# A change to a kernel

A Trainium2 kernel in raw Bass. Each change is traced through the code before it is run; then its result is given, and at the end why.

## The inputs

From the reference program:

~~~python
kernel_name = 'mk_decoder_preln_d1_seqx_r4_f2b62f'
~~~

The reference program's inputs, by name, type and shape:

~~~text
x: float32 [16, 128, 512]
ctx_2048: float32 [16, 128, 512]
mask_BxS2_ik0: int32 [16, 128]
L0_attn_time_maa_x: float32 [1, 1, 512]
L0_attn_time_maa_w: float32 [1, 1, 512]
L0_attn_time_maa_k: float32 [1, 1, 512]
L0_attn_time_maa_v: float32 [1, 1, 512]
L0_attn_time_maa_r: float32 [1, 1, 512]
L0_attn_time_maa_g: float32 [1, 1, 512]
L0_attn_time_maa_w1: float32 [512, 160]
L0_attn_time_maa_w2: float32 [5, 32, 512]
L0_attn_time_decay: float32 [1, 1, 512]
L0_attn_time_decay_w1: float32 [512, 64]
L0_attn_time_decay_w2: float32 [64, 512]
L0_attn_time_faaaa: float32 [8, 64]
L0_attn_W_r: float32 [512, 512]
L0_attn_W_k: float32 [512, 512]
L0_attn_W_v: float32 [512, 512]
L0_attn_W_g: float32 [512, 512]
L0_attn_W_o: float32 [512, 512]
L0_attn_ln_gamma: float32 [512]
L0_attn_ln_beta: float32 [512]
L0_xattn_Wq: float32 [512, 512]
L0_xattn_bq: float32 [512]
L0_xattn_Wk: float32 [512, 512]
L0_xattn_bk: float32 [512]
L0_xattn_Wv: float32 [512, 512]
L0_xattn_bv: float32 [512]
L0_xattn_Wo: float32 [512, 512]
L0_xattn_bo: float32 [512]
L0_xattn_ln_gamma: float32 [512]
L0_xattn_ln_beta: float32 [512]
L0_xattn_residual_scale: float32 []
L0_ffn_w1: float32 [2048, 512]
L0_ffn_b1: float32 [2048]
L0_ffn_w2: float32 [512, 2048]
L0_ffn_b2: float32 [512]
~~~

## The kernel

This version passes the check below. Parts that the changes do not touch are left out, as marked.

~~~python
from contextlib import ExitStack
import numpy as np
import concourse.bass as bass
from concourse import mybir
F32 = mybir.dt.float32
F32R = mybir.dt.float32r
BF16 = mybir.dt.bfloat16
I32 = mybir.dt.int32
I16 = mybir.dt.int16
ALU = mybir.AluOpType
ACT = mybir.ActivationFunctionType
AX_X = mybir.AxisListType.X
B, T, C = 16, 128, 512
P = 128
# ... lines 15 to 30 left out
def reached(item, first):
    return not isinstance(item, int) or item >= first
def wide(ap, shape):
    return ap.to_broadcast(shape)
# ... lines 35 to 49 left out
def rwkv_parts(nc, a, x_out, persist, space, psum, ctx, late, semaphores):
    sb = space.put
    def sem(name):
        semaphores.append(ctx.enter_context(nc.semaphore("r_" + name)))
        return semaphores[-1]
# ... lines 55 to 63 left out
    S = sb("S", [P, NC, 2 * T])
    y = sb("y", [P, 2, C])
    half = {"r": (sb("xrh", [P, NC, 2 * T], F32R), sb("xrl", [P, NC, 2 * T], F32R))}
    W = {n: (sb(f"W{n}h", [P, NC, C], F32R), sb(f"W{n}l", [P, NC, C], F32R)) for n in "okrvg"}
# ... lines 68 to 100 left out
    raw_g = space.over("raw_g", [P, NC, C], F32, "S")
    X0, X1 = psum["X0"], psum["X1"]
    X2, L = (psum["S"][:, n:n + 2, :].rearrange("p j c -> p (j c)") for n in (0, 2))
# ... lines 104 to 180 left out
    weights_v = {n: a["W" + n].rearrange("(k p) c -> p k c", p=P) for n in "kgvro"}
# ... lines 182 to 188 left out
    w2_pieces = ((PY[:, :, :].rearrange("p k t -> p (k t)"), 0, 2),
                 (y[:, :, :].rearrange("p b c -> p (b c)"), 2, 4),
                 (S[:, :, :].rearrange("p k t -> p (k t)"), 4, 5))
# ... lines 192 to 317 left out
    def scalar(act, x, ffn):
        def split_weight(n):
# ... lines 320 to 322 left out
            act.activation(W[n][0][:, :, :], chunks(stage[n]), ACT.Copy).then_inc(wsplit_hi, 1)
# ... lines 324 to 327 left out
        def stack_rows(j, at):
            act.activation(stack[at:at + D_MIX, j, :], a4[D_MIX * j:D_MIX * j + D_MIX, :], ACT.Copy).then_inc(stacked, 1)
# ... lines 330 to 347 left out
        def stack_last(p):
            act.wait_ge(a_tanh, 5 * (p + 1))
            for at in (0, 2 * D_MIX):
                act.activation(stack[at:at + D_MIX, 4, :], a5[0:D_MIX, :], ACT.Copy).then_inc(g_stacked, 1)
        def hi(p, j):
# ... lines 353 to 359 left out
            act.activation(half[n][0][:, :, :], xf[(j + 1) % 2][:, :, :], ACT.Copy).then_inc(hi_ready, 1)
        def accept_wide(r, i):
            act.wait_ge(level_half, 2 * (STEPS * r + i + 1))
            if i == STEPS - 1:
                for b in range(2):
                    act.activation(across[:, :, b, :, :], last_level_ps()[half_rows(b), :, :, :], ACT.Copy).then_inc(A_wide, 1)
# ... lines 366 to 368 left out
            for side in range(2):
# ... lines 370 to 372 left out
                act.activation(out, got, ACT.Copy).then_inc(A_wide, 1)
        def step(n, p, q, r):
            first = p == 0
            f, s_, t_ = p is not None, q is not None, r is not None
            if t_:
                act.wait_ge(bonus_turned, r + 1)
                act.activation(turned_bonus[:, :], X0[:, C:C + 2 * T], ACT.Copy).then_inc(bonus_out, 1)
# ... lines 380 to 388 left out
            if f:
# ... lines 390 to 394 left out
                act.activation(xn_now(), X1[:, :].rearrange("p (g t) -> p g t", t=T), ACT.Copy).then_inc(xnT_ready, 1)
                if first:
                    act.wait_ge(w2_in, 3 * 16)
                    for raw, j0, j1 in w2_pieces:
                        act.activation(w2s[:, j0:j1, :].rearrange("d j c -> d (j c)"), raw[0:MIX_ROWS, 0:C * (j1 - j0)], ACT.Copy).then_inc(w2_hi, 1)
# ... lines 400 to 402 left out
            if s_:
# ... lines 404 to 409 left out
                act.activation(K[:, q % 2, :], X0[:, :], ACT.Copy).then_inc(k_ready, 1)
# ... lines 411 to 424 left out
            if s_:
# ... lines 426 to 428 left out
                act.activation(R[:, :, :].rearrange("p g t -> p (g t)"), X1[:, :], ACT.Copy).then_inc(r_ready, 1)
# ... lines 430 to 438 left out
            if t_:
# ... lines 440 to 443 left out
                act.activation(y[:, :, :].rearrange("p b c -> p (b c)"), X2[:, :], ACT.Copy).then_inc(y_ready, 1)
# ... lines 445 to 469 left out
            if s_:
# ... lines 471 to 473 left out
                act.activation(V[:, :, :].rearrange("p b c -> p (b c)"), X0[:, :], ACT.Copy).then_inc(v_ready, 1)
# ... lines 475 to 485 left out
            if t_:
# ... lines 487 to 490 left out
                act.activation(half["r"][0][:, :, :], z, ACT.Copy).then_inc(zh_ready, 1)
            if f:
                hi(p, 2)
            if s_:
# ... lines 495 to 497 left out
                act.activation(S[:, :, :].rearrange("p k t -> p (k t)"), X0[:, :], ACT.Tanh, scale=0.5).then_inc(g_tanh, 1)
# ... lines 499 to 516 left out
    def tensor(pe, x, ffn):
        def turn(out, in_):
            return pe.transpose(out, in_, ident[:, :])
        def mix(p, j, ps):
# ... lines 521 to 536 left out
            for k in range(NC):
                mm = pe.matmul(ps[:, 2 * T * k:2 * T * (k + 1)], w2s[:, at, P * k:P * k + P], stack[:, at, :], start=True, stop=True)
            mm.then_inc(m_done, 1)
        def channel_major(n, ps, m):
            xh, xl = half[n]
            for k in range(NC):
                mm = product(pe, ps[:, 2 * T * m:2 * T * (m + 1)],
                             (W[n][0][:, k, P * m:P * m + P], W[n][1][:, k, P * m:P * m + P]),
                             (xh[:, k, :], xl[:, k, :]), k == 0, k == NC - 1)
            return mm
        def token_major(n, xs, ps, b):
            xh, xl = xs
            for k in range(NC):
                mm = product(pe, ps[:, C * b:C * b + C],
                             (xh[:, k, T * b:T * b + T], xl[:, k, T * b:T * b + T]),
                             (W[n][0][:, k, :], W[n][1][:, k, :]), k == 0, k == NC - 1)
# ... lines 553 to 572 left out
        def level(r, i):
# ... lines 574 to 585 left out
            ps = level_ps(i)
            for part in range(2):
# ... lines 588 to 590 left out
                for k in range(NC // 2 * part, NC // 2 * (part + 1)):
                    for b in range(2):
# ... lines 593 to 598 left out
                        for side in range(2):
                            for par in range(2):
                                at = T * g + HALF * side
                                mm = pe.matmul(ps[half_rows(side), par, b, k, :], K[head_rows(par), r % 2, at:at + HALF],
# ... lines 603 to 795 left out
    def vector(dve, x, ffn):
        def absorb(column):
            dve.memset(spare[:, column:column + 1], 0.0)
        def split_weight(n):
            dve.wait_ge(wsplit_hi, split_order.index(n) + 1)
            dve.tensor_tensor(W[n][1][:, :, :], chunks(stage[n]), W[n][0][:, :, :].bitcast(F32), ALU.subtract).then_inc(wsplit_lo, 1)
        def norm(n):
# ... lines 803 to 810 left out
            dve.tensor_scalar(vef[:, :], mvf[:, :, 1], EPS_LN, None, ALU.add).then_inc(var_eps, 1)
# ... lines 812 to 817 left out
        def maa_x(p):
# ... lines 819 to 823 left out
            for k in range(NC):
                dve.scalar_tensor_tensor(
                    xf[0][:, k, :].rearrange("p (b t) -> p b t", b=2), xx[:, k, :].rearrange("p (b t) -> p b t", b=2),
                    maa[:, k:k + 1], xnT[:, k, :, 1:T + 1], ALU.mult, ALU.add).then_inc(xxx_ready, 1)
        def mix(p, j):
# ... lines 829 to 839 left out
            ps = (X0, X0, X0, X1, X1)[j]
            dve.tensor_tensor(xf[(j + 1) % 2][:, :, :].rearrange("p k t -> p (k t)"), ps[:, :],
                              xx[:, :, :].rearrange("p k t -> p (k t)"), ALU.mult).then_inc(mix_ready, 1)
        def xf_sum(p, j):
            dve.wait_ge(mix_ready, 5 * p + j + 1)
            out = xf[(j + 1) % 2]
            dve.tensor_tensor(eights(out), eights(out), xn_now(), ALU.add).then_inc(xf_ready, 1)
# ... lines 847 to 850 left out
        def accept(i):
            m = LEVELS[i]
            if i == 0:
                out = within.rearrange("p a b k (n two) -> p (a b k) n two", two=2)[:, :, :, 1]
                got = level_ps(i).rearrange("p a b k n -> p (a b k) n")
                dve.tensor_tensor(out, got, wide(masks[:, 0, :].bitcast(F32).unsqueeze(1), [P, 4 * NC, HALF // 2]), ALU.mult).then_inc(A_part, 1)
# ... lines 857 to 859 left out
            mask = wide(masks[:, i, :].rearrange("p (n m) -> p n m", m=m).unsqueeze(1), [P, 4 * NC, HALF // 2 // m, m])
            dve.copy_predicated(out, mask, got).then_inc(A_part, 1)
        def level(r, i):
            m = LEVELS[i]
            for part in range(2):
# ... lines 865 to 876 left out
                dve.tensor_tensor(right, right, wide(decay.unsqueeze(2), right.shape), ALU.mult).then_inc(R_up, 1)
                left = K[:, r % 2, NC * T * part:NC * T * (part + 1)].rearrange("p (n two m) -> p n two m", two=2, m=m)[:, :, 0, :]
                late = level_D(i, 1)[:, count * part:count * (part + 1)]
                dve.tensor_tensor(left, left, wide(late.unsqueeze(2), left.shape), ALU.mult).then_inc(K_up, 1)
# ... lines 881 to 892 left out
        def place_bonus(r):
# ... lines 894 to 897 left out
            dve.copy_predicated(within.rearrange("p a b k t -> p (a b k) t"), wide(diagonal.unsqueeze(1), shape),
                                wide(dg.unsqueeze(2), shape)).then_inc(diag_ready, 1)
# ... lines 900 to 912 left out
        def y_stats(r):
            dve.wait_ge(y_squared, r + 1)
            dve.tensor_reduce(sm[:, 0, :], ysq.rearrange("p b (h n) -> p (b h) n", n=N), AX_X, ALU.add).then_inc(y_sums, 1)
            dve.wait_ge(y_sums, r + 1)
            dve.tensor_scalar(sm[:, 1, :], sm[:, 0, :], 1.0 / N, EPS_WKV, ALU.mult, ALU.add).then_inc(y_var, 1)
        def y_scale(r):
            dve.wait_ge(y_rstd, r + 1)
            dve.wait_ge(y_ready, r + 1)
            dve.tensor_tensor(by_head(y), by_head(y), wide(sm[:, 2, :].unsqueeze(2), heads), ALU.mult).then_inc(y_scaled, 1)
        def z_gate(r):
            dve.wait_ge(z_affine, NC * (r + 1))
            dve.wait_ge(g_ready, r + 1)
            dve.tensor_tensor(z, z, S[:, :, :], ALU.mult).then_inc(z_gated, 1)
        def center_v():
            per_head = stage["v"].rearrange("p (g n) -> p g n", n=N)
            dve.wait_ge(wload["v"], 16)
            dve.tensor_reduce(vmean, per_head, AX_X, ALU.add).then_inc(v_sums, 1)
# ... lines 930 to 932 left out
            dve.tensor_tensor(per_head, per_head, wide(vmean.unsqueeze(2), [P, NC * H, N]), ALU.subtract).then_inc(v_centered, 1)
# ... lines 934 to 940 left out
        def step(n, p, q, r):
# ... lines 942 to 965 left out
            if f:
                maa_x(p)
                if first:
# ... lines 969 to 973 left out
                    dve.tensor_scalar(stack[3 * D_MIX:MIX_ROWS, :, :].rearrange("d j t -> d (j t)"),
                                      wide(ident[3 * D_MIX:MIX_ROWS, 0:1], [2, 5 * 2 * T]), 0.0, 1.0, ALU.mult, ALU.add).then_inc(ones_ready, 1)
# ... lines 976 to 1042 left out
            if s_:
                dve.wait_ge(g_tanh, q + 1)
                flat = S[:, :, :].rearrange("p k t -> p (k t)")
                dve.scalar_tensor_tensor(flat, flat, 1.0, X0[:, :], ALU.add, ALU.mult).then_inc(g_ready, 1)
# ... lines 1047 to 1057 left out
            if t_:
# ... lines 1059 to 1061 left out
                dve.tensor_tensor(flat, flat, X2[:, :], ALU.add).then_inc(x1_ready, 1)
# ... lines 1063 to 1069 left out
def cross_parts(nc, a, x_out, persist, space, psum, ctx, semaphores):
# ... lines 1071 to 1073 left out
    def sem(name):
        semaphores.append(ctx.enter_context(nc.semaphore("c_" + name)))
        return semaphores[-1]
    W = {n: (over(f"X{n}h", [P, NC, C], F32R, f"W{m}h"), over(f"X{n}l", [P, NC, C], F32R, f"W{m}l")) for n, m in zip("qkvo", "krvg")}
# ... lines 1078 to 1081 left out
    brow = over("brow", [P, C], F32, "stack")
# ... lines 1083 to 1085 left out
    ones2 = over("ones2", [P, T], F32R, "stack", 4 * (2 * C + P))
    lnb = over("lnb", [P, C], F32, "a4")
    bias2 = over("bias2", [P, C], F32R, "xx")
    ct = over("ct", [P, NC, 2 * T], F32, "xnT")
    xt = over("cxt", [P, 2, C], F32, "xt")
    Q = over("Q", [P, NC, 2 * T], F32, "w1")
    xs = (over("cxh", [P, NC, 2 * T], F32R, "xkh"), over("cxl", [P, NC, 2 * T], F32R, "xkl"))
    cs = (over("cch", [P, NC, 2 * T], F32R, "xvh"), over("ccl", [P, NC, 2 * T], F32R, "xvl"))
    K = over("Kx", [P, NC, 2 * T], F32, "xgh")
    V = over("Vx", [P, 2, C], F32, "xgl")
    wq = over("wq", [P, PAIRS, FF], BF16, "R")
    o = over("o", [P, NC, 2, T], F32, "R", 8 * FF * 2)
    rec = over("rec", [P, 2, C], F32, "R", 9 * FF * 2)
    d = over("d", [P, 2, C], F32, "y")
    os_ = (over("coh", [P, NC, 2 * T], F32R, "xrh"), over("col", [P, NC, 2 * T], F32R, "xrl"))
    wch = over("cwch", [P, FF], F32, "Woh")
    xr = over("cxr", [P, 2, C], F32, "Wol")
    below = over("below", [P, FF], BF16, "Wol", 4 * 2 * C)
    bq = sb("bq", [P, NC])
    bk = sb("bk", [P, NC])
    rs = sb("rs", [P, 1])
    rs2 = sb("rs2", [P, 1])
    keep = sb("keep", [P, B], I32)
    upper = sb("upper", [P, B])
    wsum = sb("wsum", [P, 2])
    cspare = sb("cspare", [P, 2])
    ones_head = sb("ones_head", [P, XD])
    stf = sb("cstf", [P, 2, 6])
    mvf = sb("cmvf", [P, 2, 2])
    vef = sb("cvef", [P, 2])
    rsf = sb("crsf", [P, 2])
    std = sb("std", [P, 2, 6])
    mvd = sb("mvd", [P, 2, 2])
    ved = sb("ved", [P, 2])
    rsd = sb("rsd", [P, 2])
    shd = sb("shd", [P, 2])
    shf = sb("shf", [P, 2])
    ident, mhalf = persist["ident"], persist["mhalf"]
    PFa, PFb, S = psum["X0"], psum["X1"], psum["S"]
    wload = {n: sem(f"wload_{n}") for n in "qkvo"}
    wsplit_hi = sem("wsplit_hi")
    wsplit_lo = sem("wsplit_lo")
    cload_late = sem("cload_late")
    setup = sem("setup")
    prepared = sem("prepared")
    wsum_done = sem("wsum_done")
    x_in, ctx_in, xr_in, x2_out, wch_in = (sem(n) for n in ("x_in", "ctx_in", "xr_in", "x2_out", "wch_in"))
    stats, aggr, xn_ready = (sem(n) for n in ("stats", "aggr", "xn_ready"))
    var_eps, rstd = sem("var_eps"), sem("rstd")
    x_turned = sem("x_turned")
    xh_ready, xl_ready, ch_ready, cl_ready, oh_ready, ol_ready = (sem(n) for n in ("xh", "xl", "ch", "cl", "oh", "ol"))
    q_done, k_done, v_done, out_done = (sem(n) for n in ("q_done", "k_done", "v_done", "out_done"))
    q_ready, k_ready = sem("q_ready"), sem("k_ready")
    v_ready = sem("v_ready")
    scores_done = sem("scores_done")
    clipped = sem("clipped")
    exps = sem("exps")
    pv_done = sem("pv_done")
    rec_ready = sem("rec_ready")
    o_ready = sem("o_ready")
    delta = sem("delta")
    d_stats, d_aggr = sem("d_stats"), sem("d_aggr")
    d_var, d_pow, d_rstd = sem("d_var"), sem("d_pow"), sem("d_rstd")
    d_norm = sem("d_norm")
    d_affine = sem("d_affine")
    shifted = sem("shifted")
# ... lines 1152 to 1157 stand in the diff
    x_v = x_out.rearrange("(n b) t c -> n t b c", b=2)
    ctx_v = a["ctx"].rearrange("n p k b t -> n p k (b t)")
    weights_v = {n: a["X" + n].rearrange("(k p) c -> p k c", p=P) for n in "qkvo"}
    split_order = "qkvo"
    def flat(t):
        return t[:, :, :].rearrange("p a b -> p (a b)")
    def chunks(t):
        return t[:, :, :, :].rearrange("p j k t -> p j (k t)")
    def run_to_last(eng, step):
        for n in range(2, 4):
            step(*(n - s if n >= s else None for s in range(4)))
        with eng.Fori(4, PAIRS) as p:
            step(*(p - s if s else p for s in range(4)))
        step(None, PAIRS - 1, PAIRS - 2, PAIRS - 3)
    def sync(sp):
        def load_weight(n):
            if n in "vo":
                sp.wait_ge(wsplit_lo, split_order.index(n) - 1)
            sp.dma_start(chunks(stage[n]), weights_v[n]).then_inc(wload[n], 16)
        def first():
            sp.dma_start(xt[:, :, :], x_v[0]).then_inc(x_in, 16)
            sp.dma_start(ct[:, :, :], ctx_v[0]).then_inc(ctx_in, 16)
        def constants():
            sp.dma_start(bq[:, :], a["bq"]).then_inc(cload_late, 16)
            sp.dma_start(bk[:, :], a["bk"]).then_inc(cload_late, 16)
            sp.dma_start(keep[:, :], a["keep"]).then_inc(cload_late, 16)
            sp.dma_start(lng[:, :], a["lng"].partition_broadcast(P)).then_inc(cload_late, 16)
            sp.dma_start(lnb[:, :], a["lnb"].partition_broadcast(P)).then_inc(cload_late, 16)
            sp.dma_start(rs[:, :], a["rs"].partition_broadcast(P)).then_inc(cload_late, 16)
        def bias_rows():
            sp.wait_ge(setup, 1)
            sp.dma_start(bvc[:, :], a["bv"]).then_inc(bias_in, 16)
            for row in (0, XD):
                sp.dma_start(brow[row:row + 1, :], a["bo"].rearrange("(o c) -> o c", o=1)).then_inc(bias_in, 16)
        def early(n):
            sp.wait_ge(x_turned, n)
            sp.dma_start(xt[:, :, :], x_v[n]).then_inc(x_in, 16)
            sp.wait_ge(cl_ready, n)
            sp.dma_start(ct[:, :, :], ctx_v[n]).then_inc(ctx_in, 16)
        def load_ternary(q):
            if reached(q, 1):
                sp.wait_ge(ternary, q)
            sp.dma_start(wch[:, :], a["wff"][q]).then_inc(wch_in, 16)
        def load_residual(r):
            if reached(r, 1):
                sp.wait_ge(x2_out, 16 * r)
            sp.dma_start(xr[:, :, :], x_v[r]).then_inc(xr_in, 16)
        def store(r):
            sp.wait_ge(x2_ready, r + 1)
            sp.dma_start(x_v[r], xr[:, :, :]).then_inc(x2_out, 16)
        def step(n, p, q, r):
            if n is not None:
                if reached(n, 3):
                    early(n)
            if q is not None:
                load_ternary(q)
            if r is not None:
                load_residual(r)
                store(r)
        def finish(f, done):
            for n in range(2, 4):
                step(*(n - s if n >= s else None for s in range(4)))
            for semaphore in done:
# ... lines 1221 to 1244 left out
            f["rest"](B - 2)
        return {"first": first, "load_weight": load_weight, "constants": constants, "bias_rows": bias_rows, "early": early, "run": finish}
    def gpsimd(pool):
        def inverse(n):
            pool.wait_ge(var_eps, n + 1)
            pool.tensor_tensor(rsf[:, :], vef[:, :], mhalf[:, 0:2], ALU.pow).then_inc(rstd, 1)
        def step(n, p, q, r):
            if r is not None:
                pool.wait_ge(d_var, r + 1)
                pool.tensor_tensor(rsd[:, :], ved[:, :], mhalf[:, 0:2], ALU.pow).then_inc(d_pow, 1)
            if n is not None:
                inverse(n)
        def finish(f):
            run_to_last(pool, step)
            pool.wait_ge(q_ready, NC * PAIRS)
            pool.wait_ge(cl_ready, PAIRS)
            f["open"]()
            f["step"](0)
            step(None, None, PAIRS - 1, PAIRS - 2)
            f["step"](1)
            f["middle"](0)
            f["front"](2)
            f["step"](3)
            step(None, None, None, PAIRS - 1)
            f["rest"](4)
        return {"rstd": inverse, "run": finish}
    def scalar(act):
        def split_weight(n):
            act.wait_ge(wload[n], 16)
            act.activation(W[n][0][:, :, :], chunks(stage[n]), ACT.Copy).then_inc(wsplit_hi, 1)
        def attend(q, b):
            act.wait_ge(clipped, 2 * q + b + 1)
            e = E[b][:, :, :, :].rearrange("p j k t -> p (j k t)")
            act.activation(e, e, ACT.Exp, scale=float(1.0 / np.sqrt(XD))).then_inc(exps, 1)
        def add_bias(p, ps, bias, out, done, ready):
            act.wait_ge(done, p + 1)
            if reached(p, 1):
                act.wait_ge(scores_done, 2 * p)
            for k in range(NC):
                act.activation(out[:, k, :], ps[:, 2 * T * k:2 * T * (k + 1)], ACT.Identity, bias=bias[:, k:k + 1]).then_inc(ready, 1)
        def high_ctx(p):
            act.wait_ge(ctx_in, 16 * (p + 1))
            if reached(p, 1):
                act.wait_ge(v_done, p)
            act.activation(flat(cs[0]), flat(ct), ACT.Copy).then_inc(ch_ready, 1)
        def high_x(p):
            act.wait_ge(x_turned, p + 1)
            act.activation(flat(xs[0]), PFb[:, :], ACT.Copy).then_inc(xh_ready, 1)
        def bias_q(p):
            if isinstance(p, int) and p == 0:
                act.wait_ge(cload_late, 6 * 16)
            add_bias(p, PFa, bq, Q, q_done, q_ready)
        def bias_k(p):
            add_bias(p, PFb, bk, K, k_done, k_ready)
        def normalize(n):
            act.wait_ge(shifted, n + 1)
            for b in range(2):
                act.activation(xt[:, b, :], xt[:, b, :], ACT.Identity, bias=shf[:, b:b + 1], scale=rsf[:, b:b + 1]).then_inc(xn_ready, 1)
        def bias_high():
            act.wait_ge(bias_sum, 1)
            act.activation(bias2[:, :], brow[:, :], ACT.Copy).then_inc(bias_hi, 1)
        def copy_v(p):
            act.wait_ge(v_done, p + 1)
# ... lines 1308 to 1318 stand in the diff
                act.wait_ge(out_done, q)
            act.activation(flat(os_[0]), o[:, :, :, :].rearrange("p k b t -> p (k b t)"), ACT.Copy).then_inc(oh_ready, 1)
        def normalize_delta(r):
            act.wait_ge(d_shifted, r + 1)
            for b in range(2):
                act.activation(d[:, b, :], d[:, b, :], ACT.Identity, bias=shd[:, b:b + 1], scale=rsd[:, b:b + 1]).then_inc(d_norm, 1)
        def step(n, p, q, r):
# ... lines 1326 to 1333 stand in the diff
                normalize_delta(r)
            if q is not None:
                attend(q, 1)
            if p is not None:
                bias_q(p)
            if n is not None:
                normalize(n)
            if p is not None:
                bias_k(p)
            if q is not None:
                high_out(q)
            if p is not None:
                copy_v(p)
# ... lines 1347 to 1353 stand in the diff
            normalize_delta(last - 1)
            f["gelu"](0)
            f["copy_x"](1)
            f["center"](0)
            f["square"](0)
            high_out(last)
# ... lines 1360 to 1366 stand in the diff
            normalize_delta(last)
            f["rest"](5)
        return {"split_weight": split_weight, "high_ctx": high_ctx, "high_x": high_x, "bias_q": bias_q, "bias_k": bias_k, "normalize": normalize,
                "bias_high": bias_high, "copy_v": copy_v, "run": finish}
    def tensor(pe):
        def turn(ps, src, signal):
            for k in range(NC):
                for b in range(2):
                    mm = pe.transpose(ps[:, (2 * k + b) * T:(2 * k + b + 1) * T], src[:, b, P * k:P * k + P], ident[:, :])
            mm.then_inc(signal, 1)
        def channel_major(n, x, ps, m, k):
            xh, xl = x
            return product(pe, ps[:, 2 * T * m:2 * T * (m + 1)],
# ... lines 1380 to 1386 stand in the diff
            for k in range(NC):
                mm = pe.matmul(S[0:2 * XD, 3, :], bvw[:, k, :], chunks(stage["o"])[:, k, :], start=k == 0, stop=k == NC - 1)
            mm.then_inc(bv_done, 1)
        def token_major(n, x, ps, b, k, first):
            xh, xl = x
            return product(pe, ps, (xh[:, k, T * b:T * b + T], xl[:, k, T * b:T * b + T]),
                           (W[n][0][:, k, :], W[n][1][:, k, :]), first, k == NC - 1)
# ... lines 1394 to 1400 stand in the diff
                mm = pe.matmul(ps, os_[1][:, k, T * b:T * b + T], W["o"][0][:, k, :], start=False, stop=k == NC - 1)
            return mm
        def project_out(r):
            if isinstance(r, int) and r == 0:
# ... lines 1405 to 1412 stand in the diff
                mm = out_low(S[:, b, :], b)
            mm.then_inc(out_done, 1)
        def scores(q, b):
            if b == 0:
                pe.wait_ge(q_ready, NC * (q + 1))
                pe.wait_ge(k_ready, NC * (q + 1))
                if reached(q, 1):
                    pe.wait_ge(delta, q)
            else:
                pe.wait_ge(clipped, 2 * q + 1)
            for k in range(NC):
                for j in range(4):
                    rows = slice(XD * j, XD * j + XD)
                    mm = pe.matmul(S[:, j, T * k:T * k + T], K[rows, k, T * b:T * b + T], Q[rows, k, T * b:T * b + T],
                                   start=True, stop=True)
            mm.then_inc(scores_done, 1)
        def weigh(q, b):
            pe.wait_ge(exps, 2 * q + b + 1)
            if b == 0:
                pe.wait_ge(clipped, 2 * q + 2)
                pe.wait_ge(v_ready, q + 1)
            for k in range(NC):
                for j in range(4):
                    channels = slice(P * k + XD * j, P * k + XD * j + XD)
                    pe.matmul(S[XD * j:XD * j + XD, 2 * b, T * k:T * k + T], V[:, b, channels], E[b][:, j, k, :], start=True, stop=True)
            for j in range(4):
                mm = pe.matmul(S[XD * j:XD * j + XD, 2 * b + 1, :], ones_head[:, :], E[b][:, j, :, :].rearrange("p k t -> p (k t)"),
                               start=True, stop=True)
            mm.then_inc(pv_done, 1)
        def turn_x(p):
            pe.wait_ge(xn_ready, 2 * (p + 1))
            if reached(p, 1):
                pe.wait_ge(k_ready, NC * p)
            turn(PFb, xt, x_turned)
        def q_chunk(p, m):
            if m == 0:
                if isinstance(p, int) and p == 0:
                    pe.wait_ge(wsplit_lo, 1)
                pe.wait_ge(xl_ready, p + 1)
                if reached(p, 1):
                    pe.wait_ge(v_ready, p)
            for k in range(NC):
                mm = channel_major("q", xs, PFa, m, k)
            if m == NC - 1:
                mm.then_inc(q_done, 1)
        def k_chunk(p, m):
            if m == 0:
                if isinstance(p, int) and p == 0:
                    pe.wait_ge(wsplit_lo, 2)
                pe.wait_ge(cl_ready, p + 1)
            for k in range(NC):
                mm = channel_major("k", cs, PFb, m, k)
            if m == NC - 1:
                mm.then_inc(k_done, 1)
        def v_rows(p, b):
            if b == 0:
                if isinstance(p, int) and p == 0:
                    pe.wait_ge(wsplit_lo, 3)
                pe.wait_ge(q_ready, NC * (p + 1))
            for k in range(NC):
                mm = token_major("v", cs, PFa[:, C * b:C * b + C], b, k, k == 0)
            if b == 1:
                mm.then_inc(v_done, 1)
        def sum_weights():
            pe.wait_ge(setup, 3)
            pe.matmul(S[:, 2, 0:2], ones[:, :], wsum[:, :], start=True, stop=True).then_inc(wsum_done, 1)
        def step(n, p, q, r):
            f, b_ = p is not None, q is not None
            if f and reached(p, 2):
# ... lines 1482 to 1486 left out
            if b_:
                if isinstance(q, int) and q == 0:
# ... lines 1489 to 1505 left out
            if b_:
                weigh(q, 1)
            if f:
                v_rows(p, 0)
                v_rows(p, 1)
        def finish(f):
            last = PAIRS - 1
            run_to_last(pe, step)
            project_out(last - 1)
            scores(last, 0)
            pe.wait_ge(k_ready, NC * PAIRS)
            pe.wait_ge(v_ready, PAIRS)
            f["turn_x"](0)
            scores(last, 1)
            pe.wait_ge(ternary, PAIRS)
            f["product"](0)
            weigh(last, 0)
            weigh(last, 1)
            f["turn_x"](1)
            f["product"](1)
            project_out(last)
            pe.wait_ge(o_ready, 2 * PAIRS)
            f["turn_x"](2)
            pe.wait_ge(delta, PAIRS)
            f["rest"](3)
        return {"turn_x": turn_x, "q_chunk": q_chunk, "k_chunk": k_chunk, "v_rows": v_rows, "sum_weights": sum_weights, "project_bv": project_bv,
                "run": finish}
    def vector(dve):
        def absorb(column):
            dve.memset(cspare[:, column:column + 1], 0.0)
        def split_weight(n):
            dve.wait_ge(wsplit_hi, split_order.index(n) + 1)
            dve.tensor_tensor(W[n][1][:, :, :], chunks(stage[n]), W[n][0][:, :, :].bitcast(F32), ALU.subtract).then_inc(wsplit_lo, 1)
        def norm(n):
            dve.wait_ge(x_in, 16 * (n + 1))
            for b in range(2):
                dve.bn_stats(stf[:, b, :], xt[:, b, :]).then_inc(stats, 1)
            dve.wait_ge(stats, 2 * (n + 1))
            absorb(0)
            for b in range(2):
                dve.bn_aggr(mvf[:, b, :], stf[:, b, :]).then_inc(aggr, 1)
            dve.wait_ge(aggr, 2 * (n + 1))
            dve.tensor_scalar(vef[:, :], mvf[:, :, 1], EPS_LN, None, ALU.add).then_inc(var_eps, 1)
        def norm_shift(n):
            dve.wait_ge(rstd, n + 1)
            dve.scalar_tensor_tensor(shf[:, :], mvf[:, :, 0], -1.0, rsf[:, :], ALU.mult, ALU.mult).then_inc(shifted, 1)
        def low(p, halves, ps, hi, ready):
            dve.wait_ge(hi, p + 1)
            dve.tensor_tensor(flat(halves[1]), ps, flat(halves[0]).bitcast(F32), ALU.subtract).then_inc(ready, 1)
        def clip(q, b):
            dve.wait_ge(scores_done, 2 * q + b + 1)
            if b == 0:
                if reached(q, 1):
                    dve.wait_ge(pv_done, 2 * q)
            dve.tensor_scalar(E[b][:, :, :, :].rearrange("p j k t -> p (j k t)"), S[:, :, :].rearrange("p j n -> p (j n)"),
                                             upper[:, bass.ds(q * 2 + b, 1)], -LIMIT, ALU.min, ALU.max).then_inc(clipped, 1)
        def attended(q, b):
            dve.wait_ge(pv_done, 2 * q + b + 1)
            dve.reciprocal(rec[:, b, :], S[:, 2 * b + 1, :]).then_inc(rec_ready, 1)
            if b == 0:
                if reached(q, 1):
                    dve.wait_ge(oh_ready, q)
# ... lines 1568 to 1573 stand in the diff
                dve.bn_stats(std[:, b, :], d[:, b, :]).then_inc(d_stats, 1)
            dve.wait_ge(d_stats, 2 * (q + 1))
            absorb(1)
            for b in range(2):
                dve.bn_aggr(mvd[:, b, :], std[:, b, :]).then_inc(d_aggr, 1)
            dve.wait_ge(d_aggr, 2 * (q + 1))
            dve.tensor_scalar(ved[:, :], mvd[:, :, 1], rs2[:, :], EPS_LN, ALU.mult, ALU.add).then_inc(d_var, 1)
        def last_norm(q):
            dve.wait_ge(d_pow, q + 1)
            dve.tensor_scalar(rsd[:, :], rsd[:, :], rs[:, :], None, ALU.mult).then_inc(d_rstd, 1)
            dve.wait_ge(d_rstd, q + 1)
            dve.scalar_tensor_tensor(shd[:, :], mvd[:, :, 0], -1.0, rsd[:, :], ALU.mult, ALU.mult).then_inc(d_shifted, 1)
        def last_gain(r):
            dve.wait_ge(d_norm, 2 * (r + 1))
            dve.tensor_tensor(d[:, :, :], d[:, :, :], wide(lng[:, :].unsqueeze(1), [P, 2, C]), ALU.mult).then_inc(d_affine, 1)
        def last_shift(r):
            dve.wait_ge(d_affine, 2 * r + 1)
            dve.tensor_tensor(d[:, :, :], d[:, :, :], wide(lnb[:, :].unsqueeze(1), [P, 2, C]), ALU.add).then_inc(d_affine, 1)
        def add_last(r):
            last_shift(r)
            dve.wait_ge(d_affine, 2 * (r + 1))
            dve.wait_ge(xr_in, 16 * (r + 1))
            dve.tensor_tensor(xr[:, :, :], xr[:, :, :], d[:, :, :], ALU.add).then_inc(x2_ready, 1)
        def quantize(p):
            dve.wait_ge(wch_in, 16 * (p + 1))
            dve.tensor_scalar(below[:, :], wch[:, :], persist["bounds"][:, bass.ds(p + PAIRS, 1)], None, ALU.is_lt).then_inc(below_ready, 1)
            dve.wait_ge(below_ready, p + 1)
            dve.scalar_tensor_tensor(wq[:, bass.ds(p, 1), :].rearrange("p o f -> p (o f)"), wch[:, :],
                                                persist["bounds"][:, bass.ds(p, 1)], below[:, :], ALU.is_gt, ALU.subtract).then_inc(ternary, 1)
        def prepare():
            dve.wait_ge(cload_late, 6 * 16)
            dve.tensor_scalar(rs[:, :], rs[:, :], 0.0, 0.3, ALU.max, ALU.min).then_inc(prepared, 1)
            dve.tensor_scalar(upper[:, :], keep[:, :], 0.5, None, ALU.is_gt).then_inc(prepared, 1)
            dve.wait_ge(prepared, 2)
            dve.tensor_tensor(rs2[:, :], rs[:, :], rs[:, :], ALU.mult).then_inc(prepared, 1)
            dve.tensor_scalar(upper[:, :], upper[:, :], 2.0 * LIMIT, -LIMIT, ALU.mult, ALU.add).then_inc(prepared, 1)
            dve.wait_ge(prepared, 4)
            dve.wait_ge(bias_in, 3 * 16)
            for at in (0, XD):
                dve.tensor_copy(bvw[:, :, at:at + 1], bvc[:, :].unsqueeze(2)).then_inc(bv_wide, 1)
            dve.tensor_scalar(ones2[:, :], wide(mhalf[:, 0:1], [P, T]), -2.0, None, ALU.mult).then_inc(bias_lo, 1)
        def step(n, p, q, r):
# ... lines 1616 to 1621 stand in the diff
                last_stats(r)
            if n is not None:
                norm(n)
            if r is not None:
                last_norm(r)
            if q is not None:
                clip(q, 1)
            if n is not None:
                norm_shift(n)
            if q is not None:
                quantize(q)
                attended(q, 0)
                attended(q, 1)
            if r is not None:
                last_gain(r)
            if q is not None:
                low(q, os_, o[:, :, :, :].rearrange("p k b t -> p (k b t)"), oh_ready, ol_ready)
            if r is not None:
                add_last(r)
        def wipe():
            dve.memset(bvw[:, :, :], 0.0)
            dve.memset(brow[:, :], 0.0).then_inc(setup, 1)
            dve.memset(ones[:, :], 1.0).then_inc(setup, 1)
            sums = persist["abs_sum"][:, :].rearrange("p (w k) -> p w k", w=2)
            dve.tensor_reduce(wsum[:, :], sums, AX_X, ALU.add).then_inc(setup, 1)
            dve.memset(ones_head[:, :], 1.0)
        def sum_bias():
            dve.wait_ge(bv_done, 1)
            dve.tensor_tensor(brow[0:2 * XD, :], brow[0:2 * XD, :], S[0:2 * XD, 3, :], ALU.add).then_inc(bias_sum, 1)
        def lower_bias():
            dve.wait_ge(bias_hi, 1)
            rows = slice(XD, XD + 1)
            dve.tensor_tensor(bias2[rows, :], brow[rows, :], bias2[rows, :].bitcast(F32), ALU.subtract).then_inc(bias_lo, 1)
        def bounds():
            dve.wait_ge(wsum_done, 1)
            ws = persist["wscale"]
            dve.tensor_scalar(ws[:, :], S[:, 2, 0:2], 1.0 / (FF * C), 1e-8, ALU.mult, ALU.max).then_inc(setup, 1)
            dve.wait_ge(setup, 4)
            for w in range(2):
                for side in range(2):
                    at = PAIRS * side + 4 * w
                    dve.tensor_scalar(persist["bounds"][:, at:at + 4], wide(ws[:, w:w + 1], [P, 4]), 0.5 - side, None, ALU.mult).then_inc(setup, 1)
        def rest(f):
            dve.wait_ge(setup, 8)
            last = PAIRS - 1
# ... lines 1667 to 1672 stand in the diff
            clip(last, 1)
            last_norm(last - 1)
            f["step"](1)
            attended(last, 0)
            attended(last, 1)
            f["middle_variance"](0)
            f["middle"](0)
            low(last, os_, o[:, :, :, :].rearrange("p k b t -> p (k b t)"), oh_ready, ol_ready)
            f["middle_scale"](0)
            f["front"](2)
# ... lines 1683 to 1688 stand in the diff
            f["step"](5)
            last_gain(last)
            add_last(last)
            f["rest"](6)
        return {"clear": wipe, "bounds": bounds, "sum_bias": sum_bias, "lower_bias": lower_bias, "prepare": prepare, "split_weight": split_weight, "norm": norm, "norm_shift": norm_shift,
                "low_ctx": lambda p: low(p, cs, flat(ct), ch_ready, cl_ready), "low_x": lambda p: low(p, xs, PFb[:, :], xh_ready, xl_ready), "run": rest}
    return {"sync": sync, "gpsimd": gpsimd, "scalar": scalar, "tensor": tensor, "vector": vector}, wq
def ffn_parts(nc, a, x_out, persist, space, psum, ctx):
    def sem(name):
        return ctx.enter_context(nc.semaphore("f_" + name))
    sb = Space(nc, space.spots["Wkh"]).put
    w1b = sb("w1b", [P, FF], BF16)
    xt = [sb(f"fxt{n}", [P, C]) for n in range(2)]
    xm = [sb(f"fxm{n}", [P, C]) for n in range(2)]
    xqT = [sb(f"xqT{n}", [P, NC + 1, T], BF16) for n in range(2)]
    g = sb("g", [P, FF])
    gc = sb("gc", [P, FF])
    gm = sb("gm", [P, FF])
    sq = sb("sq", [P, FF], BF16)
    xo = [sb(f"xo{n}", [P, C]) for n in range(2)]
    sb = Space(nc, space.spots["xkh"]).put
    hqT = [sb(f"hqT{n}", [P, NF, T], BF16) for n in range(2)]
    xr = [sb(f"fxr{n}", [P, C]) for n in range(2)]
    xb = [sb(f"xb{n}", [P, C]) for n in range(2)]
    sb = Space(nc, space.spots["xnT"]).put
    b2 = sb("b2", [P, C])
    identb = sb("identb", [P, P], BF16)
    pieces = [sb(f"pieces{n}", [P, P], BF16) for n in range(2)]
    fspare = sb("fspare", [P, 1])
    inv_w1 = sb("inv_w1", [P, 1])
    ws127 = sb("ws127", [P, 2])
    b1c = sb("b1c", [P, NF])
    b1r = [sb(f"b1r{n}", [P, NF]) for n in range(2)]
    b1p = [sb(f"b1p{n}", [P, NF], BF16) for n in range(3)]
    st = sb("fst", [P, 6])
    mv = sb("fmv", [P, 2])
    s1 = [sb(f"s1_{n}", [P, 8]) for n in range(2)]
    pres = [sb(f"pres{n}", [P, 3]) for n in range(2)]
    s2 = [sb(f"s2_{n}", [P, 12]) for n in range(2)]
    identf, fmhalf = persist["ident"], persist["mhalf"]
    S = psum["S"]
    Hp = psum["F"][:, :, :].rearrange("p j c -> p (j c)")
    TH = S[:, 0:2, :].rearrange("p j c -> p (j c)").bitcast(BF16).rearrange("p (k t) -> p k t", t=T)
    TX = S[:, 2, :].bitcast(BF16).rearrange("p (k t) -> p k t", t=T)
    TX_first = psum["F"][:, 3, :].bitcast(BF16).rearrange("p (k t) -> p k t", t=T)
    O = S[:, 3, :]
    w1q = persist["wq"][:, 0:4, :]
    w2q = persist["wq"][:, 4:8, :].rearrange("p a (b c) -> p (a b) c", c=C)
    ws = persist["wscale"]
    biases_in, b1_in, rows_in = (sem(n) for n in ("biases_in", "b1_in", "rows_in"))
    x_in = [sem(f"x_in{n}") for n in range(2)]
    xr_in = [sem(f"xr_in{n}") for n in range(2)]
    out_out = [sem(f"out_out{n}") for n in range(2)]
    s_ident, s_unit, s_zero, s_b1 = (sem(n) for n in ("ident", "unit", "zero", "b1"))
    s_stats, s_aggr, s_var, s_pow1, s_xc, s_xmax = (sem(n) for n in ("stats", "aggr", "var", "pow1", "xc", "xmax"))
    s_xclip, s_xrec, s_xscale, s_xdq, s_xm = (sem(n) for n in ("xclip", "xrec", "xscale", "xdq", "xm"))
    s_inv, s_piece, s_pres = (sem(n) for n in ("inv", "piece", "pres"))
    s_x_turned, s_p_turned, s_xT_ready, s_pT_ready, s_h_done = (sem(n) for n in ("x_turned", "p_turned", "xT_ready", "pT_ready", "h_done"))
    s_gelu, s_mean, s_centered, s_square, s_hmax = (sem(n) for n in ("gelu", "mean", "centered", "square", "hmax"))
    s_var2, s_pow2, s_hclip, s_hrec, s_hscale, s_hdq = (sem(n) for n in ("var2", "pow2", "hclip", "hrec", "hscale", "hdq"))
    s_gm, s_h_turned, s_hT_ready, s_o_done, s_xb, s_out = (sem(n) for n in ("gm", "h_turned", "hT_ready", "o_done", "xb", "out"))
    x_v = x_out
# ... lines 1751 to 1785 left out
    def gpsimd(pool):
        def front(f):
# ... lines 1788 to 1797 left out
            for i in range(3):
# ... lines 1799 to 1802 left out
                pool.tensor_copy(pc[:, 3 * i:3 * i + 3], wide(pr[:, i:i + 1], [P, 3])).then_inc(s_piece, 1)
# ... lines 1804 to 1806 left out
        def middle(m):
# ... lines 1808 to 1814 left out
            pool.tensor_tensor(xb[m % 2][:, :], xr[m % 2][:, :], b2[:, :], ALU.add).then_inc(s_xb, 1)
# ... lines 1816 to 1838 left out
    def scalar(act):
# ... lines 1840 to 1843 left out
        def copy_x(t):
            act.wait_ge(s_x_turned, t + 1)
            act.wait_ge(s_p_turned, t + 1)
            act.activation(xqT[t % 2][:, 0:NC, :], turned(t)[:, 0:NC, :].bitcast(I16), ACT.Copy, bias=-OFFSET).then_inc(s_xT_ready, 1)
            act.activation(xqT[t % 2][:, NC, :], turned(t)[:, NC, :], ACT.Copy).then_inc(s_pT_ready, 1)
        def center(m):
            act.wait_ge(s_gelu, m + 1)
            act.activation(s2[m % 2][:, 1:2], s2[m % 2][:, 0:1], ACT.Copy, scale=-1.0 / FF).then_inc(s_mean, 1)
# ... lines 1852 to 1855 left out
        def copy_h(b):
# ... lines 1857 to 1859 left out
            act.activation(hqT[b % 2][:, :, :], TH[:, :, :].bitcast(I16), ACT.Copy, bias=-OFFSET).then_inc(s_hT_ready, 1)
# ... lines 1861 to 1936 left out
    def vector(dve):
        def front(f):
# ... lines 1939 to 1945 left out
            dve.tensor_scalar(s[:, 1:2], mv[:, 1:2], 1.0 + EPS_LN, EPS_LN * EPS_LN, ALU.mult, ALU.add).then_inc(s_var, 1)
# ... lines 1947 to 1956 left out
        def front_scale(f):
# ... lines 1958 to 1968 left out
            dve.tensor_scalar(xm[f % 2][:, :], x[:, :], s[:, 5:6], MAGIC + OFFSET, ALU.mult, ALU.add).then_inc(s_xm, 1)
# ... lines 1970 to 1973 left out
        def middle_variance(m):
            s = s2[m % 2]
            dve.wait_ge(s_square, m + 1)
            dve.tensor_scalar(s[:, 2:3], s[:, 4:5], 1.0 / FF, EPS_LN, ALU.mult, ALU.add).then_inc(s_var2, 1)
        def middle_scale(m):
# ... lines 1979 to 1990 left out
            dve.tensor_scalar(gm[:, :], gc[:, :], s[:, 8:9], MAGIC + OFFSET, ALU.mult, ALU.add).then_inc(s_gm, 1)
        def output(b):
# ... lines 1993 to 1997 left out
            dve.scalar_tensor_tensor(xo[b % 2][:, :], O[:, :], s2[b % 2][:, 9:10], xb[b % 2][:, :], ALU.mult, ALU.add).then_inc(s_out, 1)
# ... lines 1999 to 2026 left out
def decoder_layer(nc, a, out):
# ... lines 2028 to 2030 left out
    with ExitStack() as ctx:
        projections = ctx.enter_context(nc.psum_tensor("P4", [P, 4, C], F32))
        psum = {"F": projections, "S": ctx.enter_context(nc.psum_tensor("S4", [P, 4, C], F32))}
# ... lines 2034 to 2056 left out
def kernel(**inputs):
# ... lines 2058 to 2089 left out
    for n in "rkvgo":
        arrays["W" + n] = attn("W_" + n).T
    def cross(name):
        return np.asarray(inputs["L0_xattn_" + name])
    for n in "qkvo":
        arrays["X" + n] = cross("W" + n).T
# ... lines 2096 to 2110 left out
~~~

## The check

Each version is built for the chip and then run in the instruction-level simulator with its race detector on. The run must end, and the outputs must be finite and agree with the reference within bounds. A version can fail by a data race, a semaphore race, a deadlock, NaN or inf, wrong values, a read of memory that it has not written, or a refusal by the build. The simulator fills memory that was never written with NaN and refuses most reads of bytes that still belong to an earlier tile. The race detector takes semaphore waits and drains, with what follows from them, as order. Queue order serves between TensorE's matmuls and transposes, except in the row-tile case below; on another engine it does not order a compute instruction's write after an earlier compute instruction's read, whatever the distance. It also counts as data races, when nothing orders them, two engines on one PSUM bank and 32-partition quadrant, reads included; two matmuls from different row tiles of one tiling mode into one bank and quadrant; and two Pool instructions in which different Q7 cores both read or both write the same 16 partitions, the cores being counted from each operand's start partition. A wait on an engine's compute instruction covers its earlier compute instructions. Most reads of SBUF or PSUM bytes last written under another tensor's name are refused, padding included.

## Change 1, to the kernel above

~~~diff
--- before.py
+++ after.py
@@ -1152,6 +1152,7 @@
     d_shifted = sem("d_shifted")
     bias_in, bias_hi, bias_lo = sem("bias_in"), sem("bias_hi"), sem("bias_lo")
     bv_wide, bv_done, bias_sum = sem("bv_wide"), sem("bv_done"), sem("bias_sum")
+    row_done, row_ready = sem("row_done"), sem("row_ready")
     x2_ready = sem("x2_ready")
     below_ready = sem("below_ready")
     ternary = sem("ternary")
@@ -1308,11 +1309,9 @@
             if reached(p, 1):
                 act.wait_ge(pv_done, 2 * p)
             act.activation(flat(V), PFa[:, :], ACT.Copy).then_inc(v_ready, 1)
-        def copy_delta(r):
-            act.wait_ge(out_done, r + 1)
-            if reached(r, 1):
-                act.wait_ge(x2_ready, r)
-            act.activation(d[:, :, :], S[:, 0:2, :], ACT.Copy).then_inc(delta, 1)
+        def copy_row():
+            act.wait_ge(row_done, 1)
+            act.activation(brow[:, :], S[:, 0, :], ACT.Copy).then_inc(row_ready, 1)
         def high_out(q):
             act.wait_ge(o_ready, 2 * (q + 1))
             if reached(q, 1):
@@ -1326,8 +1325,8 @@
             if p is not None and reached(p, 2):
                 high_ctx(p)
                 high_x(p)
-            if r is not None:
-                copy_delta(r)
+            if isinstance(r, int) and r == 0:
+                copy_row()
             if q is not None:
                 attend(q, 0)
             if r is not None:
@@ -1347,7 +1346,6 @@
         def finish(f):
             last = PAIRS - 1
             run_to_last(act, step)
-            copy_delta(last - 1)
             f["copy_x"](0)
             attend(last, 0)
             attend(last, 1)
@@ -1360,7 +1358,6 @@
             f["gelu"](1)
             f["center"](1)
             f["square"](1)
-            copy_delta(last)
             f["copy_x"](2)
             f["copy_h"](0)
             f["step"](4)
@@ -1380,7 +1377,7 @@
                            (W[n][0][:, k, P * m:P * m + P], W[n][1][:, k, P * m:P * m + P]),
                            (xh[:, k, :], xl[:, k, :]), k == 0, k == NC - 1)
         def add_row(ps):
-            pe.matmul(ps, ones2[:, :], bias2[:, :], start=True, stop=False)
+            return pe.matmul(ps, ones2[:, :], bias2[:, :], start=True, stop=True)
         def project_bv():
             pe.wait_ge(bv_wide, 2)
             pe.wait_ge(wload["o"], 16)
@@ -1394,7 +1391,7 @@
         def out_high(ps, b):
             for k in range(NC):
                 high = os_[0][:, k, T * b:T * b + T]
-                pe.matmul(ps, high, W["o"][1][:, k, :], start=False, stop=False)
+                pe.matmul(ps, high, W["o"][1][:, k, :], start=k == 0, stop=False)
                 pe.matmul(ps, high, W["o"][0][:, k, :], start=False, stop=False)
         def out_low(ps, b):
             for k in range(NC):
@@ -1405,8 +1402,10 @@
                 pe.wait_ge(wsplit_lo, 4)
                 pe.wait_ge(bias_lo, 2)
             pe.wait_ge(oh_ready, r + 1)
+            if isinstance(r, int) and r == 0:
+                add_row(S[:, 0, :]).then_inc(row_done, 1)
+                pe.wait_ge(row_ready, 1)
             for b in range(2):
-                add_row(S[:, b, :])
                 out_high(S[:, b, :], b)
                 if b == 0:
                     pe.wait_ge(ol_ready, r + 1)
@@ -1568,6 +1567,13 @@
             dve.wait_ge(rec_ready, 2 * q + b + 1)
             dve.tensor_tensor(o[:, :, b, :], S[:, 2 * b, :].rearrange("p (k t) -> p k t", k=NC),
                               rec[:, b, :].rearrange("p (k t) -> p k t", k=NC), ALU.mult).then_inc(o_ready, 1)
+        def add_row(r):
+            dve.wait_ge(out_done, r + 1)
+            if isinstance(r, int) and r == 0:
+                dve.wait_ge(row_ready, 1)
+            else:
+                dve.wait_ge(x2_ready, r)
+            dve.tensor_tensor(d[:, :, :], S[:, 0:2, :], wide(brow[:, :].unsqueeze(1), [P, 2, C]), ALU.add).then_inc(delta, 1)
         def last_stats(q):
             dve.wait_ge(delta, q + 1)
             for b in range(2):
@@ -1616,6 +1622,8 @@
             if p is not None and reached(p, 2):
                 low(p, cs, flat(ct), ch_ready, cl_ready)
                 low(p, xs, PFb[:, :], xh_ready, xl_ready)
+            if r is not None:
+                add_row(r)
             if q is not None:
                 clip(q, 0)
             if r is not None:
@@ -1667,6 +1675,7 @@
             run_to_last(dve, step)
             quantize(last)
             f["open"]()
+            add_row(last - 1)
             f["step"](0)
             clip(last, 0)
             last_stats(last - 1)
@@ -1683,6 +1692,7 @@
             last_gain(last - 1)
             add_last(last - 1)
             f["step"](3)
+            add_row(last)
             last_stats(last)
             last_norm(last)
             f["step"](4)
~~~

### Trace

1. Hunks in order.
   - Semaphores `row_done`, `row_ready` are added.
   - ACT: `copy_delta` (S banks 0-1 to `d`, increments `delta`) goes. `copy_row` (S bank 0 to `brow`) appears.
   - ACT step: `copy_row` runs only at integer r == 0.
   - ACT finish: `copy_delta(last - 1)` and `copy_delta(last)` go.
   - PE `add_row`: a complete group, `stop=True`, returned.
   - PE `out_high`: `start=k == 0` on its first product.
   - PE `project_out`: the row product once, at r == 0, into `S[:, 0, :]`, then a wait on `row_ready`.
   - DVE `add_row(r)`: `d = S[:, 0:2, :] + brow`, increments `delta`.
   - DVE step: `add_row(r)` before `clip(q, 0)`.
   - DVE rest: `add_row(last - 1)` after `f["open"]()`, and `add_row(last)` after `f["step"](3)`.

2. The row itself. `ones2` is 1.0 everywhere (mhalf times -2.0), and `bias2` holds the high part in row 0 and the low part in row XD, with zeros elsewhere. The product therefore gives the bias in every one of the 128 output rows. `copy_row` fills all of `brow` with it. Adding `brow`, broadcast over two batches, replaces the accumulated bias in each bank.

3. Is `brow` overwritten while an older reader runs? Its readers are `bias_high` (ACT) and `lower_bias` (DVE). `lower_bias` waits for `bias_hi`, and increments `bias_lo`. PE waits `bias_lo, 2` before the row product, whose only increments are the `ones2` write and `lower_bias`. `copy_row` waits `row_done, 1`. That chain orders both readers before the write. `add_row(0)` waits `row_ready, 1` before reading. Closed.

4. PSUM. At r = 0 the row product is guarded by `oh_ready, 1`, which follows `o_ready` and so DVE's reads of S for pair 0. ACT reads bank 0 after `row_done`. PE waits `row_ready, 1` before `out_high` writes bank 0 again. The group opens with `start=True` at k = 0 on the low-weight product, then all others add, and `out_low` stops it. The Trainium skill's PSUM page says the first matmul of a group clears has_written bits over the bank, and each b has its own bank. Closed.

5. Does r == 0 happen as an integer? `run_to_last` at n = 2 gives r None, at n = 3 gives (3, 2, 1, 0). The Fori trips give an expression, and the last step gives r = 5 with PAIRS = 8. So `copy_row` runs once. ACT precedes it by `high_x(2)`, which needs `x_turned` 3 from PE. Whether PE's `turn_x(2)` stands before `project_out(0)` in its step lies in lines left out (1482 on). The printed fragment shows the `f and reached(p, 2)` block at the head of the step, which fits `turn_x` first. No cycle is shown there.

6. Middle trips. At n = 5, r = 2, q = 3: `add_row(2)` waits `out_done, 3` and `x2_ready, 2`. The latter is met by `add_last(1)` in the previous trip. `delta` becomes 3, and PE's `scores(3, 0)` waits `delta, 3`. DVE issues `add_row(2)` before `clip(3, 0)`, which waits for those scores. Ordered, no cycle. `d` is free, since `x2_ready` 2 follows the last read of `d` for r = 1.

7. Legality of the DVE add: one PSUM input, one SBUF input with a zero step, fp32 output, all starting at partition 0. The Vector engine may take one tensor from PSUM. Closed.

8. The tail, r = 6. PE finish starts with `project_out(6)`, whose `ol_ready` 7 came from DVE's last loop step. DVE then does `quantize(7)`, `f["open"]`, `add_row(6)` with `x2_ready` 6 met by six `add_last` calls. `delta` = 7 releases `scores(7, 0)`. Nothing that `add_row(6)` needs stands behind it in the printed lines. Closed.

9. The tail, r = 7. Question: `delta` 8 used to come from ACT, independently of DVE's queue. What stands in front of it now? DVE runs `add_last(last - 1)`, `f["step"](3)`, then `add_row(last)`. PE runs `project_out(last)`, `f["turn_x"](2)`, then `pe.wait_ge(delta, PAIRS)`, and only then `f["rest"](3)`. So anything in DVE's `f["step"](3)` that needs PE work from `rest(3)` closes a cycle.

10. What is in `f["step"](3)`? Its body is left out, but step 2 is printed opened up in DVE's `rest`: `middle_variance(0)`, `middle(0)`, `middle_scale(0)`, `front(2)`. It runs between `f["step"](1)` and `f["step"](3)`. Step 3 thus holds `middle_scale(1)`, which writes `gm[:, :]`. `gm = sb("gm", [P, FF])` has one buffer, unlike `xm` or `xqT`, which have two.

11. Who reads `gm`? The transposes of h for tile 0, into `TH`, which is `S[:, 0:2, :]`. Those are the very banks that `project_out(last)` fills and that `delta` 8 frees. PE issues before the `delta` wait only `turn_x(0)`, `product(0)`, `turn_x(1)`, `product(1)`, `turn_x(2)`. The transposes of h(0) are therefore in `rest(3)`, and ACT's `copy_h(0)` agrees: it stood right after the old `copy_delta(last)` and `copy_x(2)`.

12. `middle_scale(1)` must wait for those transposes (`s_h_turned` 1), or the base would overwrite `gm` with tile 0 unread; the base passes the race detector, so such an order exists. The wait line itself is in 1979 to 1990, left out.

13. The resulting cycle: DVE in `f["step"](3)` waits for h(0) turned; PE, before turning h(0), waits `delta` 8; `delta` 8 is incremented by `add_row(7)`, queued on DVE behind `f["step"](3)`. Before the change, ACT gave `delta` 8 after `f["square"](1)`, which needs only `product(1)` and earlier, so no cycle existed. `last_stats(last)` stood after step 3 too, but nobody waited on it there.

14. Remaining: SBUF growth is none, as `brow` already exists. Is its spot reused by the feed-forward tiles? Those starting at `xnT` take about 2 KiB for `b2` plus small tiles, inside the roughly 4 KiB that `ct` used. `lnb` on `a4` already stays live as long. No fault shown.

15. Weighing: the row copy, PSUM groups and loop trips close. The late `add_row(last)` behind `f["step"](3)` forms a DVE-PE cycle on every schedule, given a single `gm`. The one unseen part is the exact wait in `middle_scale`. The forecast is a hang in the tail, after all earlier pairs have run.

Verdict before the run: it deadlocks (chance of passing: 12 in 100).

### Result

The version deadlocked.

~~~text
DeadlockException: Deadlock detected!
simulate(): machine quiescent with 9 timeline(s) still parked — deadlock:
  Core 0: PE waits for DVE, DVE waits for PE.
  The program has branches, so an instruction said to be still to come may never run.
  Core 0: PE is stuck at I-8399 (EventSemaphore, just before kernel.py:1908): c_delta (Sem226) is 7 and must be >= 8. DVE I-11327 (TensorTensor, kernel.py:1576) would add 1, but comes 2 instructions after I-11324, where DVE is stuck.
  Core 0: DVE is stuck at I-11324 (TensorScalarPtr, kernel.py:2001): f_h_turned (Sem150) is 0 and must be >= 1. PE I-8415 (Matmult, kernel.py:1908) would add 1, but comes 16 instructions after I-8399, where PE is stuck; 15 more instructions would add to it.
  Core 0: ACT is stuck at I-2040 (Activation, kernel.py:1870): f_h_turned (Sem150) is 0 and must be >= 1. PE I-8415 (Matmult, kernel.py:1908) would add 1, but comes 16 instructions after I-8399, where PE is stuck; 15 more instructions would add to it.
  Core 0: SP is stuck at I-550 (DMACopy, kernel.py:1789): f_out (Sem146) is 0 and must be >= 1. DVE I-11344 (TensorScalarPtr, kernel.py:2008) would add 1, but comes 12 instructions after I-11324, where DVE is stuck; 15 more instructions would add to it.
  Core 0: PL is stuck at I-788 (TensorTensor, kernel.py:1255): c_d_var (Sem229) is 7 and must be >= 8. DVE I-11336 (Tensor
~~~

## Trying a fix

Steps 9 to 13 found it. PE waits at `c_delta`, 7 of 8; DVE I-11324 waits at `f_h_turned`, 0 of 1, with `add_row(last)` queued behind it. The repair must issue that add before `f["step"](3)`, after `add_last(last - 1)`, which supplies `x2_ready` 7.

~~~diff
--- before.py
+++ after.py
@@ -1692,6 +1692,6 @@
             last_gain(last - 1)
             add_last(last - 1)
+            add_row(last)
             f["step"](3)
-            add_row(last)
             last_stats(last)
             last_norm(last)
~~~

DVE's `low(last, ...)` already needs ACT's `high_out(last)`, which follows `copy_x(1)`, so PE can reach `product(1)` and `project_out(last)` without DVE's step 3. Then `out_done` 8 and `x2_ready` 7 release `add_row(last)`, and `delta` 8 lets PE turn h. `d` is free by then. The risks are a left-out wait in `product(1)` on later DVE work, and a race or wrong value in the tail that the hang hid; both look small. Chance of passing: 88 in 100.

The patched version passed the check.

The run confirms the order: the add no longer stands behind the wait that needed it, and the other tail waits hold in the simulator (the patched version was not run on a chip). This cures the cycle. It gives up an overlap: DVE cannot start `f["step"](3)` until PE finishes `project_out(last)`. The forecast left a wait in `product(1)` open, on left-out lines; the passing run shows that it closes no cycle. The try's "must" is too strong: any place for the add after `add_last(last - 1)` and ahead of the wait for the turned h would open this cycle too.

## Why change 1 failed

The rule comes from the code: each engine issues in order, and waits across engines must not close a cycle. Before the change, `copy_delta(last)` on ACT raised the last `delta`, and nothing ahead of it on that queue waited for DVE's `f["step"](3)`.

A chip would hang too (not run): the Trainium skill's page on debugging hangs names unsatisfiable semaphore waits as a cause.

The trace in hindsight. The forecast of a hang was right. Steps 9 to 13 decided it.

Step 13 is false in "nobody waited on it there": Pool's `pool.wait_ge(d_var, r + 1)` waits for 8 from `last_stats(last)`, and the message shows Pool parked on it. It is no part of the cycle. Step 9's "independently of DVE's queue" is too strong, and step 13's "needs only `product(1)` and earlier", an account that also rested on unseen lines, leaves the same wait out: the old `copy_delta(last)` waited for `x2_ready` 7, which DVE's `add_last(last - 1)` raises. That call stands before `f["step"](3)`, so the old order still had no cycle. Step 3's list of earlier readers of `brow` misses DVE's `sum_bias`; `bias_sum`, on which `bias_high` waits, puts it in the same chain.

Step 12's wait, step 10's contents of `f["step"](3)` and step 11's place for the transposes rested on left-out lines, so step 15's "The one unseen part" is false; the message confirms DVE's wait for the turned h and that PE turns h behind its wait for `delta`. Doubts in steps 5 and 14, the order of `turn_x(2)` and the lifetime of `brow`, are settled by the patched version, which keeps both and passes.

To carry over. When a semaphore's increment moves from one engine to another, list what stands ahead of it on the new queue and check whether any of that needs, directly or through other engines, work the waiting engine issues after its wait. Check the drained tail apart from the loop, since here only the last pair closed the cycle.
